# A change to a kernel

A Trainium2 kernel in raw Bass. Each change is traced through the code before it is run; then its result is given, and at the end why.

## The inputs

From the reference program:

~~~python
kernel_name = 'mk_seq_postln_d1_jaxref_r4_9dc92a'
_drawn_inputs = setup_inputs
def setup_inputs(seed: int=0):
    np.random.seed(seed)
    _w = jnp.asarray
    def _L0_attn_setup():
        import jax, jax.numpy as jnp
        import numpy as np
        D_MODEL = 256
        D_STATE = 64
        EXPAND = 2
        D_INNER = D_MODEL * EXPAND
        DT_RANK = 32
        B, L = (4, 1024)
        key = jax.random.key(seed)
        ks = jax.random.split(key, 8)
        s = lambda fan_in: 1.0 / np.sqrt(fan_in)
        return {'x': jax.random.normal(ks[0], (B, L, D_MODEL), dtype=jnp.float32), 'W_in': jax.random.uniform(ks[1], (2 * D_INNER, D_MODEL), minval=-s(D_MODEL), maxval=s(D_MODEL)), 'conv_w': jax.random.uniform(ks[2], (D_INNER, 1, 4), minval=-s(4), maxval=s(4)), 'conv_b': jax.random.uniform(ks[3], (D_INNER,), minval=-s(4), maxval=s(4)), 'W_x': jax.random.uniform(ks[4], (DT_RANK + 2 * D_STATE, D_INNER), minval=-s(D_INNER), maxval=s(D_INNER)), 'W_dt': jax.random.uniform(ks[5], (D_INNER, DT_RANK), minval=-s(DT_RANK), maxval=s(DT_RANK)), 'b_dt': jax.random.uniform(ks[6], (D_INNER,), minval=-s(DT_RANK), maxval=s(DT_RANK)), 'W_out': jax.random.uniform(ks[7], (D_MODEL, D_INNER), minval=-s(D_INNER), maxval=s(D_INNER))}
    _L0_attn_in = _L0_attn_setup()
    def _L0_ffn_setup():
        import jax, jax.numpy as jnp
        import numpy as np
        E = 16
        K = 4
        NG = 4
        TG = 2
        SCALE = 2.5
        NORM_TOPK = True
        H = 256
        I = 128
        SH_I = I * 2
        B, S = (2, 512)
        key = jax.random.key(seed)
        ks = jax.random.split(key, 9)
        def w(k, shape, fan_in):
            return jax.random.normal(k, shape, jnp.float32) * (1.0 / np.sqrt(fan_in))
        return {'hidden_states': jax.random.normal(ks[0], (B, S, H), jnp.float32), 'gate_w': w(ks[1], (E, H), H), 'gate_bias': jnp.zeros((E,), jnp.float32), 'Wg': w(ks[2], (E, I, H), H), 'Wu': w(ks[3], (E, I, H), H), 'Wd': w(ks[4], (E, H, I), I), 'Ws_g': w(ks[5], (SH_I, H), H), 'Ws_u': w(ks[6], (SH_I, H), H), 'Ws_d': w(ks[7], (H, SH_I), SH_I)}
    _L0_ffn_in = _L0_ffn_setup()
    _d = {'L0_attn_x': _L0_attn_in['x'], 'L0_attn_W_in': _L0_attn_in['W_in'], 'L0_attn_conv_w': _L0_attn_in['conv_w'], 'L0_attn_conv_b': _L0_attn_in['conv_b'], 'L0_attn_W_x': _L0_attn_in['W_x'], 'L0_attn_W_dt': _L0_attn_in['W_dt'], 'L0_attn_b_dt': _L0_attn_in['b_dt'], 'L0_attn_W_out': _L0_attn_in['W_out'], 'L0_ffn_gate_w': _L0_ffn_in['gate_w'], 'L0_ffn_gate_bias': _L0_ffn_in['gate_bias'], 'L0_ffn_Wg': _L0_ffn_in['Wg'], 'L0_ffn_Wu': _L0_ffn_in['Wu'], 'L0_ffn_Wd': _L0_ffn_in['Wd'], 'L0_ffn_Ws_g': _L0_ffn_in['Ws_g'], 'L0_ffn_Ws_u': _L0_ffn_in['Ws_u'], 'L0_ffn_Ws_d': _L0_ffn_in['Ws_d']}
    _x0 = _d['L0_attn_x']
    _d['L0_attn_x'] = jax.random.normal(jax.random.fold_in(jax.random.key(seed), 1), (2, 2048, 256), dtype=_x0.dtype)
    del _x0
    return _d
def setup_inputs(seed=0):
    import zlib
    import numpy as np
    out = dict(_drawn_inputs(seed))
    spreads = {'L0_ffn_gate_bias': (0.0, 0.1)}
    factors = {'L0_attn_W_x': 6.592, 'L0_attn_W_dt': 6.322, 'L0_attn_b_dt': 5.03}
    for name, (base, spread) in spreads.items():
        noise = np.random.default_rng([zlib.crc32(name.encode()), seed]).standard_normal(out[name].shape)
        drawn = base * np.exp(spread * noise) if base else spread * noise
        out[name] = jnp.asarray(drawn.astype(out[name].dtype))
    for name, factor in factors.items():
        out[name] = (out[name] * factor).astype(out[name].dtype)
    return out
~~~

## The kernel

This version passes the check below. Parts that the changes do not touch are left out, as marked.

~~~python
import concourse.bass as bass
from concourse import mybir
from contextlib import ExitStack
P = 128
F32 = mybir.dt.float32
F32R = mybir.dt.float32r
BF16 = mybir.dt.bfloat16
I32 = mybir.dt.int32
ALU = mybir.AluOpType
ACT = mybir.ActivationFunctionType
AX_X = mybir.AxisListType.X
EPS = 1e-5
# ... lines 13 to 18 left out
def mamba_moe(nc, x_tok, x_T, w_in_T, conv_w, conv_b, w_x_T, w_dt_T, b_dt, w_out_T,
# ... lines 20 to 24 left out
    E, _, I = wg_T.shape
    SH = ws_d_T.shape[0]
    T = 512
    NT = N // T
    SUB = T // P
    KD, KI, KS = D // P, DI // P, SH // P
# ... lines 31 to 38 left out
    EARLY = (HT * T * TOP - E * (P - 1)) // P // (SUB * RING) * SUB * RING
    NTILES = -(-(N * TOP + E * (P - 1)) // P // (SUB * RING)) * SUB * RING
    FIRST_DONE = -(-(HT * T * TOP + E * (P - 1)) // P // (SUB * RING)) * SUB * RING
    MOST_DONE = -(-((NT - 1) * T * TOP + E * (P - 1)) // P // (SUB * RING)) * SUB * RING
    LISTED = (EARLY, NTILES - EARLY)
# ... lines 44 to 48 left out
    gu_hi_buf = nc.dram_tensor("gu_hi_buf", (P, E * KD * 2 * I), F32).ap()
    d_hi_buf = nc.dram_tensor("d_hi_buf", (P, E * D), F32).ap()
    with ExitStack() as ctx:
# ... lines 52 to 55 left out
        psum = ctx.enter_context(nc.psum_tensor("psum", [P, 8, T], F32))
# ... lines 57 to 77 left out
        segs = slice(LEAD, LEAD + NSEG)
# ... lines 79 to 88 left out
        raw_gu = sb("raw_gu", [P, E, KD, 2 * I], F32, p0)
# ... lines 90 to 121 left out
        before = p1sb("before", [P, NG, NG])
# ... lines 123 to 152 left out
        ew_gu_lo = p2sb("ew_gu_lo", [P, E, KD, 2 * I], F32R)
        ew_d_lo = p2sb("ew_d_lo", [P, E, D], F32R)
        tiles_in = p2sb("tiles_in", [P, RING, SUB, ROW])
        ew_gu_hi = p2sb("ew_gu_hi", [P, E, KD, 2 * I], F32R)
        g_act = p2sb("g_act", [P, SUB, I])
# ... lines 158 to 161 left out
        e_act = p2sb("e_act", [P, SUB, I])
# ... lines 163 to 174 left out
        assert LATE_IN * TOP * D <= E * KD * 2 * I
# ... lines 176 to 178 left out
        names = """w_in_x0_in w_in_x1_in w_in_z0_in w_in_z1_in w_x_in w_dt_in w_out_in gate_in w_sgu_in w_sd_in consts_in bias_in
# ... lines 180 to 185 left out
            logit_mm logit_out gate_mm gate_sum gate_exp route_step sel_done rank_mm routed sent0 sent1 sent2
            sgu_mm ssilu h_done sd_mm res_done
            raw_in0 raw_in1 table_step table_mm table_done pad_at_done pad_ready pads_out w_high w_low w_stored gu_hi_in d_hi_in
            tile_in0 tile_in1 tile_in2 tile_in3 t_mm t_h t_l gu_mm g_silu e_mul at_mm a_h a_l y_mm
            y_evac y_id_done y_sent0_0 y_sent1_0 y_sent2_0 y_sent3_0 y_sent0_1 y_sent1_1 y_sent4_1 y_sent5_1
            y_in0 y_in1 y_in2 y_in3 y_in4 y_in5 y_in6 y_in7 y_in8 y_in9 y_in10 y_in11 y_in12 y_in13 y_in14 y_in15
            y_in16 y_in17 y_in18 y_in19 y_paired y_total
            y_used0 y_used1 y_used2 y_used3 y_paired_dve y_summed last_step cut_done
            o_bn o_agg o_norm o_ready o_done o_done_dve stored""".split()
        s = {n: sem(n) for n in names}
        def at_least_alone(eng, name, n):
            if isinstance(n, int):
                return at_least(eng, name, n)
            n = eng.to_reg(n)
            eng.wait_ge(s["ones_ready"], 1)
            eng.wait_ge(s[name], n)
        def at_least(eng, name, n):
            if isinstance(n, int) and n <= 0:
                return
            eng.wait_ge(s[name], n)
# ... lines 206 to 212 stand in the diff
            return RING * j + u, u % RING, j + u // RING, u % 2
        def table_values(eng, table, q, most):
            return nc.values_load_multi_w_load_instructions(
                table[0:1, bass.ds(SUB * q, SUB)], engines=(eng.engine,), min_val=0, max_val=most,
                skip_runtime_bounds_check_because="the table is clamped to these bounds")[1]
        def quads_done(tokens):
            return min(-(-(-(-(tokens * TOP + E * (P - 1)) // P)) // SUB), NQ)
        def is_first(j, u):
            return isinstance(j, int) and j == 0 and u == 0
        EQS, BQ = EARLY // SUB, MOST_DONE // SUB
        HQ, HB = FIRST_DONE // SUB, FIRST_DONE // SUB // RING
        NB = NTILES // SUB // RING
        HG = HT
        assert NB - HG >= HB and EARLY < FIRST_DONE
        def half_of(j, u):
            return int((j if isinstance(j, int) else j.min_val) * RING + u >= HQ)
# ... lines 229 to 235 stand in the diff
        BESIDE = SUB * HG
        LATE_BLOCKS = range(SUB * HG, SUB * 2 * HG)
        MOST_BLOCKS, LAST_BLOCKS = LATE_BLOCKS[:SUB * (HG - 1)], LATE_BLOCKS[SUB * (HG - 1):]
        DIRECT = MOST_BLOCKS[0:2]
        ON_DVE = LAST_BLOCKS[-1]
        PAIRED = [*MOST_BLOCKS[2:], *LAST_BLOCKS]
        NORMS = ((0, BESIDE), (SUB * HG, SUB * (HG + 2)), (SUB * (HG + 2), SUB * 2 * HG))
        assert max(b - a for a, b in NORMS) <= NORMED
        ACT_NORMED = SUB * (2 * HG - 1)
        STORED_AT = {3: ((0, 4),), 7: ((4, 8),), 11: ((8, 12),), 23: ((12, 16), (16, 20), (20, 24)),
                     27: ((26, 28),)}
        STORES = sum(map(len, STORED_AT.values())) + 3
        def out_slot(j, u):
            if u >= NQ - 2:
                return RING + u - (NQ - 2)
            return u % RING if half_of(j, u) == 0 else u % 2
        def y_left(eng, j, u):
            q, slot, turn, par = quad(j, u)
            if isinstance(q, int) and q < 0:
                return
# ... lines 256 to 259 left out
        def out_free(eng, j, u):
            if u >= NQ - 2:
                return
            y_left(eng, j, u - (RING if half_of(j, u) == 0 or half_of(j, u - 2) == 0 else 2))
        def results_sent(eng, h, end):
            for b in range((RING, 2)[h]):
                at_least(eng, f"y_sent{b}_{h}", 16 * SUB * (end // RING if h == 0 else (min(end, NQ - 2) - HQ) // 2))
            for q in range(NQ - 2, end):
                at_least(eng, f"y_sent{out_slot(0, q)}_{h}", 16 * SUB)
        def late_slot(b):
            return SUB + b - SUB * HG
        def sum_of(g, i):
            return psum[:, 2 * (g - HG) + i // 2, (i % 2) * D:(i % 2 + 1) * D]
        GU_COLS, D_COLS = KD * 2 * I, D
        GU_PIECES, PIECES = E * GU_COLS // WCOLS, (E * GU_COLS + E * D_COLS) // WCOLS
        def piece(i, gu, d):
            if i < GU_PIECES:
                n = WCOLS // GU_COLS
                return gu[:, i * n:(i + 1) * n, :, :].rearrange("p e k i -> p (e k i)")
            n, i = WCOLS // D_COLS, i - GU_PIECES
            return d[:, i * n:(i + 1) * n, :].rearrange("p e d -> p (e d)")
# ... lines 281 to 296 stand in the diff
        def x_bank(c):
            return c % 2
        DT_BANK = 2
        SPARE_BANK = 6
        WARM_TILES = 3
        def dt_bank(t, c):
            if c < 2:
                return 4 + c
            return c - 2 if t == NT - 1 else 4 + c if t == 0 else 2 + c
        def z_bank(c):
            return 2 + c % 2
        def win_half(i):
            return slice(i * DI // 2, (i + 1) * DI // 2)
        block = ctx.enter_context(nc.Block())
        taps = cw_taps
        @block.sync
        def _(sp_):
            def load_x(t):
                at_least(sp_, "x_hi_done", t)
                at_least(sp_, "x_lo_done", t)
# ... lines 317 to 345 left out
            for e in range(E):
                for i, w in enumerate((wg_T, wu_T)):
                    sp_.dma_start(raw_gu[:, e, :, i * I:(i + 1) * I],
# ... lines 349 to 381 left out
            at_least(sp_, "table_done", 2)
# ... lines 383 to 410 left out
            def load_tiles(j, u):
                q, slot, turn, _ = quad(j, u)
                if isinstance(q, int) and q == EQS:
                    at_least(sp_, "pads_out", 16 * (1 + E))
                    rows_sent(NT)
                    at_least(sp_, "table_done", 4)
# ... lines 417 to 423 left out
                if q - 1 == HQ + LAG:
                    results_sent(sp_, 0, HQ)
                for g, i in block_beside(q - 1):
# ... lines 427 to 437 left out
            for g, i in block_beside(NQ - 1):
                load_results(g, i, i, g + 1)
            results_sent(sp_, 1, BQ)
            at_least(sp_, "gu_mm", NQ)
# ... lines 442 to 452 left out
        def _(pool):
# ... lines 454 to 499 left out
            def send(t, blocks=range(SUB)):
                at_least_alone(pool, "routed", t + 1)
# ... lines 502 to 533 left out
            def send_results(j, u):
# ... lines 535 to 538 left out
                at_least_alone(pool, "y_evac", q + 1)
# ... lines 540 to 551 left out
        def _(pe):
# ... lines 553 to 564 left out
            def z_proj(t, c):
                if c == 0:
                    at_least(pe, "dt_lo", t)
                elif c == 1:
                    at_least(pe, "gate_sum", t - 1)
                    at_least(pe, "routed", t - 2)
# ... lines 571 to 618 left out
            def gate(t):
# ... lines 620 to 625 left out
                if t == NT - 1:
                    at_least(pe, "routed", t)
# ... lines 628 to 638 left out
            def shared_up(t, i):
                at_least(pe, "res_done", 2 * t)
                at_least(pe, "h_done", KS * t + i)
                for j in range(2):
                    c = slice(j * SH + i * P, j * SH + (i + 1) * P)
# ... lines 644 to 647 left out
            def ranks(t, logits_read):
                at_least(pe, "sel_done", t + 1)
                at_least(pe, "routed", t)
# ... lines 651 to 657 left out
                if t == NT - 1:
                    at = end
                    for b in range(CUTS[-1]):
                        n = sum(cut > b for cut in CUTS)
                        mm = pe.matmul(psum[:, 3, at + (len(CUTS) - n) * E:at + len(CUTS) * E]
# ... lines 663 to 665 left out
            def shared_down(t, blocks=range(SUB)):
                at_least(pe, "h_done", KS * (t + 1))
                for b in blocks:
                    o = psum[:, 6 + b // 2, (b % 2) * D:(b % 2 + 1) * D]
                    for c in range(KS):
                        mm = pe.matmul(o, sh[:, c, b * P:(b + 1) * P], wsd[:, c, :], start=c == 0, stop=c == KS - 1)
                    if b % 2:
                        mm.then_inc(s["sd_mm"], 1)
            def table_mm(h):
                at_least(pe, "table_step", sum(TABLE_STEPS[:h + 1]))
                if h == 0:
                    at_least(pe, "dt_lo", NT)
                for i, v in enumerate((tile_ef, tile_row)):
                    mm = pe.matmul(table_bank(h, i), v[:, :], ident[:, 0:LISTED[h]], start=True, stop=True)
                mm.then_inc(s["table_mm"], 1)
# ... lines 681 to 698 left out
            def tile(t):
                dt_out(t, range(0, 2))
                if t > 1:
                    shared_down(t - 2, range(2, SUB))
# ... lines 703 to 724 left out
                shared_down(t - 1, range(0, 2))
# ... lines 726 to 745 left out
            z_proj(0, 2)
            x_proj(0, 3)
            z_proj(0, 3)
            spin(7)
            pe.wait_ge(s["w_x_in"], 48)
            dt_in(0)
            pe.wait_ge(s["wdt_h"], 1)
            pe.wait_ge(s["wdt_l"], 1)
            pe.wait_ge(s["dt_ones"], 1)
            first_tile()
            pe.wait_ge(s["tri_ready"], 1)
            pe.wait_ge(s["ones_ready"], 1)
            pe.wait_ge(s["wsgu_h"], 1)
            pe.wait_ge(s["wsgu_l"], 1)
            pe.wait_ge(s["w_sd_in"], 16)
            for t in range(1, NT - 1):
                tile(t)
            def tile_experts(q):
                return table_values(pe, tile_e, q, E - 1)
            def turn_x(j, u, ks=range(KD)):
# ... lines 766 to 773 stand in the diff
                        at_least(pe, "halo_in", KI * NT)
                    for i in range(SUB):
                        mm = pe.transpose(x_turned(q, k)[:, i * P:(i + 1) * P],
                                          tiles_in[:, slot, i, k * P:(k + 1) * P], ident[:, :])
                    mm.then_inc(s["t_mm"], 1)
            def gate_up(j, u, experts):
                q, slot, turn, par = quad(j, u)
                if is_first(j, u):
# ... lines 782 to 792 stand in the diff
                        pe.matmul(o, t_hi[par][:, k, r], w_hi, start=k == 0, stop=False)
                        pe.matmul(o, t_hi[par][:, k, r], w_lo, start=False, stop=False)
                        mm = pe.matmul(o, t_lo[par][:, k, r], w_hi, start=False, stop=k == KD - 1)
                mm.then_inc(s["gu_mm"], 1)
            def turn_act(j, u):
                q, slot, turn, par = quad(j, u)
                at_least(pe, "e_mul", q + 1)
                at_least(pe, "a_l", q)
                for i in range(SUB):
                    mm = pe.transpose(psum[:, 4, i * P:(i + 1) * P], e_act[:, i, :], ident[:, :])
                mm.then_inc(s["at_mm"], 1)
            def down(j, u, experts):
                q, slot, turn, par = quad(j, u)
                if is_first(j, u):
                    at_least(pe, "d_hi_in", 32)
                    at_least(pe, "res_done", 2 * NT)
                at_least(pe, "a_l", q + 1)
                at_least(pe, "y_evac", q)
                for i, e in enumerate(experts):
                    o = psum[:, 6 + i // 2, (i % 2) * D:(i % 2 + 1) * D]
                    r = slice(i * P, (i + 1) * P)
                    w_hi, w_lo = (w[:, bass.ds(e, 1), :].squeeze(1) for w in (ew_d_hi, ew_d_lo))
                    pe.matmul(o, a_hi[:, r], w_hi, start=True, stop=False)
                    pe.matmul(o, a_hi[:, r], w_lo, start=False, stop=False)
                    mm = pe.matmul(o, a_lo[:, r], w_hi, start=False, stop=True)
# ... lines 818 to 852 stand in the diff
                    ranks(NT - 1, NT)
            t = NT - 1
            dt_out(t, range(KI))
            table_mm(0)
            at_least(pe, "logit_out", t)
            ranks(t - 2, t - 1)
            shared_down(t - 2, range(2, SUB))
            shared_up(t - 1, 0)
            at_least(pe, "routed", t - 1)
            gate_turn(t - 1)
            out_proj_by_pairs(t)
            at_least(pe, "table_done", 2)
            turn_x(0, 0)
            shared_up(t - 1, 1)
            transposes(t)
            shared_down(t - 1)
            ranks(t - 1, t)
            gate_up(0, 0, tile_experts(0))
            gate(t)
            turn_x(0, 1)
# ... lines 873 to 875 left out
            down(0, NQ - 1, tile_experts(NQ - 1))
            for b in LATE_BLOCKS[:-1]:
# ... lines 878 to 884 left out
                if b == LAST_BLOCKS[0]:
                    at_least(pe, "y_evac", NQ)
# ... lines 887 to 892 left out
        def _(act):
            A = nc.scalar.activation
            def split_x(t):
# ... lines 896 to 898 left out
                A(x_hi[:, :, :], xT[:, :, :], ACT.Copy).then_inc(s["x_hi_done"], 1)
            def conv_in(t, chunks):
                for c in chunks:
# ... lines 902 to 905 left out
                    A(xc[:, c, :], psum[:, x_bank(c), :], ACT.Identity, bias=cbias[:, c:c + 1],
                      scale=taps[:, c, HALO:HALO + 1]).then_inc(s["x_evac"], 1)
                    A(halo_x[:, c, :], psum[:, x_bank(c), T - HALO:T], ACT.Copy).then_inc(s["halo_in"], 1)
            def silu_z(t, chunks):
                for c in chunks:
                    at_least(act, "z_mm", KI * t + c + 1)
                    at_least(act, "m_done", KI * (t - 1) + c + 1)
                    A(zs[:, c, :], psum[:, z_bank(c), :], ACT.Silu).then_inc(s["z_evac"], 1)
            def silu_xc(t, chunks):
                for c in chunks:
                    at_least(act, "halo_added", PAIRS * t + c // 2 + 1)
                    A(xc[:, c, :], xc[:, c, :], ACT.Silu).then_inc(s["xc_done"], 1)
            def dt_high(t):
                at_least(act, "wx_mm", t + 1)
                at_least(act, "wdt_mm", KI * t)
                A(dt[0:3 * R, :], psum[0:3 * R, DT_BANK, :], ACT.Copy).then_inc(s["dt_hi"], 1)
            def abs_part(t, chunks):
                for c in chunks:
                    at_least(act, "wdt_mm", KI * t + c + 1)
                    at_least(act, "y_done", PAIRS * t)
                    A(sp[:, c, :], psum[:, dt_bank(t, c), :], ACT.Abs).then_inc(s["abs_done"], 1)
            def log_part(t, chunks):
                for c in chunks:
                    at_least(act, "abs_done", KI * t + c + 1)
                    A(sp[:, c, :], sp[:, c, :], ACT.Exp, scale=-1.0).then_inc(s["exp_done"], 1)
                for c in chunks:
                    at_least(act, "exp_done", KI * t + c + 1)
                    A(sp[:, c, :], sp[:, c, :], ACT.Ln, bias=1.0).then_inc(s["ln_done"], 1)
            def normalize(t):
# ... lines 935 to 937 left out
                for b in range(SUB):
                    A(row[t % ROWS][:, b, 0:D], xtok[:, b, :], ACT.Identity, bias=shift[:, b:b + 1],
                      scale=rstd[:, b:b + 1]).then_inc(s["x1_done"], 1)
            def x1T_high(t):
                at_least(act, "sgu_mm", KS * t)
                at_least(act, "logit_mm", t)
                for k in range(KD):
                    at_least(act, "xt_mm", KD * t + k + 1)
                    A(x1T_hi[:, k, :], psum[:, 4 + k, :], ACT.Copy).then_inc(s["x1T_h"], 1)
            def gate_out(t):
                at_least(act, "logit_mm", t + 1)
                A(logits[:, :], psum[0:2 * E, 3, :], ACT.Copy).then_inc(s["logit_out"], 1)
            def gate_exp(t):
                at_least(act, "gate_sum", t + 1)
                A(score[:, :, :], score[:, :, :], ACT.Exp, scale=-1.0).then_inc(s["gate_exp"], 1)
            def shared_silu(t, i):
                at_least(act, "sgu_mm", KS * t + i + 1)
                A(sg[:, i, :], psum[:, 6, :], ACT.Silu).then_inc(s["ssilu"], 1)
            def shared_weights_high():
                act.wait_ge(s["w_sgu_in"], 32)
                A(wsgu_hi[:, :, :], wsgu_f, ACT.Copy).then_inc(s["wsgu_h"], 1)
            def weights_high(i):
# ... lines 960 to 965 left out
                A(w_hi_now[:, :], piece(i, raw_gu, raw_d), ACT.Copy).then_inc(s["w_high"], 1)
# ... lines 967 to 981 left out
            def tile(t, more=True):
                gate_out(t - 1)
# ... lines 984 to 988 left out
                gate_exp(t - 1)
# ... lines 990 to 992 left out
                shared_silu(t - 1, 0)
# ... lines 994 to 999 left out
                shared_silu(t - 1, 1)
# ... lines 1001 to 1018 left out
            for i in range(2):
                for name, c in ((f"w_in_x{i}_in", win_half(i)), (f"w_in_z{i}_in", win_half(2 + i))):
                    act.wait_ge(s[name], 16)
                    A(win_hi[:, :, c], win_f[:, :, c], ACT.Copy).then_inc(s["win_h"], 1)
# ... lines 1023 to 1029 left out
            A(wdt[:, :], wdt_f, ACT.Copy).then_inc(s["wdt_h"], 1)
            silu_xc(0, range(0, 2))
            conv_in(0, range(3, KI))
            silu_z(0, range(3, KI))
            split_x(1)
            silu_xc(0, range(2, KI))
            dt_high(0)
            act.wait_ge(s["gate_in"], 16)
            A(gw_hi, gw[:, :, :], ACT.Copy).then_inc(s["gw_h"], 1)
            act.wait_ge(s["win_l"], 4)
            act.wait_ge(s["wdt_l"], 1)
            nc.scalar.preload_act_table_set("natural_log_exp_and_others")
            first_tile()
            act.wait_ge(s["wsgu_l"], 1)
            for t in range(1, NT - 1):
                tile(t, t < NT - 2)
            def x_high(j, u, k):
                q, slot, turn, par = quad(j, u)
                at_least(act, "t_mm", KD * q + k + 1)
                at_least(act, "gu_mm", q - 1)
                A(t_hi[par][:, k, :], x_turned(q, k), ACT.Copy).then_inc(s["t_h"], 1)
            def gate_silu(j, u):
# ... lines 1052 to 1058 stand in the diff
                at_least(act, "at_mm", q + 1)
                at_least(act, "y_mm", q)
                A(a_hi[:, :], psum[:, 4, :], ACT.Copy).then_inc(s["a_h"], 1)
            def result(j, u):
                q, slot, turn, par = quad(j, u)
                at_least(act, "y_mm", q + 1)
                out_free(act, j, u)
                at_least(act, "y_id_done", 2 * SUB * (q + 1))
                for i in range(SUB):
                    ins = A(y_out[out_slot(j, u)][:, i, :], psum[:, 6 + i // 2, (i % 2) * D:(i % 2 + 1) * D], ACT.Copy,
                            scale=y_w[:, q % IDS, i:i + 1])
                ins.then_inc(s["y_evac"], 1)
            def result_rows(j, u):
                q, slot, turn, par = quad(j, u)
                y_left(act, j, u - IDS)
                for i, e in enumerate(table_values(act, tile_e, q, E - 1)):
                    A(y_ids[:, q % IDS, i:i + 1], tiles_in[:, slot, i, bass.ds(D + E + e, 1)], ACT.Copy) \
                     .then_inc(s["y_id_done"], 1)
                    A(y_w[:, q % IDS, i:i + 1], tiles_in[:, slot, i, bass.ds(D + e, 1)], ACT.Copy) \
                     .then_inc(s["y_id_done"], 1)
            def store(first, end):
                at_least(act, "o_done", end)
                act.dma_start(out.rearrange("(n p) d -> p n d", p=P)[:, first:end, :],
                              res[:, first:end, :]).then_inc(s["stored"], 16)
            def out_norm(k):
                first, end = NORMS[k]
                at_least(act, "o_ready", k + 1)
                for b in range(first, min(end, ACT_NORMED)):
                    g, i = b // SUB, b % SUB
                    A(res[:, b, :], sum_of(g, i) if g >= HG else res[:, b, :], ACT.Identity,
                      bias=o_shift[k % 2][:, b - first:b - first + 1],
                      scale=o_rstd[k % 2][:, b - first:b - first + 1]).then_inc(s["o_done"], 1)
                    if b == NORMS[1][1] - 1:
                        for late in LAST_BLOCKS:
                            at_least(act, f"y_in{late_slot(late)}", 16)
                    for a, z in STORED_AT.get(b, ()):
# ... lines 1095 to 1134 stand in the diff
            log_part(t, range(0, 2))
            abs_part(t, range(2, KI))
            log_part(t, range(2, KI))
            gate_exp(t - 1)
            shared_silu(t - 1, 0)
            at_least(act, "wout_mm", 2 * NT)
            at_least(act, "w_stored", 16 * PIECES)
            at_least(act, "w_low", PIECES)
            for k in range(KD):
                x_high(0, 0, k)
            shared_silu(t - 1, 1)
# ... lines 1146 to 1153 stand in the diff
        @block.vector
        def _(dve):
            V = nc.vector
            def f32(ap):
                return ap.bitcast(F32)
            def inverse_root(v, half_bits, y, z, h, name, n):
                def then(ins):
                    nonlocal n
                    n = n + 1
                    ins.then_inc(s[name], 1)
                    dve.wait_ge(s[name], n)
                then(V.tensor_scalar(half_bits, v.bitcast(I32), 1, None, ALU.arith_shift_right))
                then(V.tensor_scalar(y.bitcast(I32), half_bits, -1.0, RSQRT_MAGIC, ALU.mult, ALU.add))
                then(V.scalar_tensor_tensor(z, v, -0.5, y, ALU.mult, ALU.mult))
                then(V.tensor_tensor(h, z, y, ALU.mult))
                V.scalar_tensor_tensor(z, h, 1.5, z, ALU.add, ALU.mult).then_inc(s[name], 1)
                n = n + 1
                then(V.scalar_tensor_tensor(y, h, 1.5, y, ALU.add, ALU.mult))
                then(V.tensor_tensor(h, z, y, ALU.mult))
                then(V.tensor_scalar(z, h, 1.5, 2.5, ALU.mult, ALU.add))
# ... lines 1174 to 1186 left out
            def conv_halo(t, i):
                at_least(dve, "conv_step", HALO * (KI * t + 2 * i + 2))
                at_least(dve, "halo_done", t + 1)
                c = slice(2 * i, 2 * i + 2)
# ... lines 1191 to 1196 left out
            def softplus(t, i):
                c = slice(2 * i, 2 * i + 2)
# ... lines 1199 to 1242 left out
            def shared_act(t, i):
                at_least(dve, "ssilu", KS * t + i + 1)
                at_least(dve, "sd_mm", 2 * t)
                V.tensor_tensor(sh[:, i, :], sg[:, i, :], psum[:, 7, :], ALU.mult).then_inc(s["h_done"], 1)
            def residual(t):
                at_least(dve, "x1_done", SUB * (t + 1))
                for h in range(2):
                    at_least(dve, "sd_mm", 2 * t + h + 1)
                    V.scalar_tensor_tensor(res[:, bass.ds(t * SUB + 2 * h, 2), :], row[t % ROWS][:, 2 * h:2 * h + 2, 0:D], 2.0,
                                           psum[:, 6 + h, :].rearrange("p (b d) -> p b d", d=D),
                                           ALU.mult, ALU.add).then_inc(s["res_done"], 1)
# ... lines 1254 to 1262 left out
            def gate_logits(t):
                dve.wait_ge(s["gate_mm"], t + 1)
                V.tensor_reduce(score[:, :, :], psum[:, 3, 0:2 * SUB * E].rearrange("p (b i e) -> p b e i", i=2, e=E),
                                axis=AX_X, op=ALU.add).then_inc(s["gate_sum"], 1)
            def route(t):
                done[0] = 0
                dve.wait_ge(s["gate_exp"], t + 1)
# ... lines 1270 to 1321 left out
            def place(t):
# ... lines 1323 to 1328 left out
                if t == NT - 1:
                    at = (3 * SUB + 1) * E
                    V.tensor_tensor(cut_counts[:, :, :], before_t.to_broadcast([P, len(CUTS), E]),
                                    psum[:, 3, at:at + len(CUTS) * E].rearrange("p (b e) -> p b e", e=E), ALU.add) \
# ... lines 1333 to 1337 left out
                V.tensor_scalar(row_id[t % ROWS][:, :, :], pos8[:, :, 0:TOP], 1.0, None, ALU.subtract).then_inc(s["routed"], 1)
# ... lines 1339 to 1359 left out
            def second_sizes():
                V.tensor_copy(pad_at[:, :], counts[0:1, NT, :]).then_inc(s["pad_at_done"], 1)
                at_least(dve, "table_mm", 1)
# ... lines 1363 to 1373 left out
                first = slice(LEAD, LEAD + E)
# ... lines 1375 to 1402 left out
            def table_out(h):
                at_least(dve, "table_mm", h + 1)
                for i, v in enumerate((tile_e, tile_at)):
                    first = sum(LISTED[:h])
                    V.tensor_copy(v[:, first:first + LISTED[h]], table_bank(h, i)).then_inc(s["table_done"], 1)
# ... lines 1408 to 1427 left out
            def tile(t, more=True):
                softplus(t, 0)
                if t > 1:
                    residual(t - 2)
                gate_logits(t - 1)
# ... lines 1433 to 1440 left out
                shared_act(t - 1, 0)
# ... lines 1442 to 1454 left out
                shared_act(t - 1, 1)
# ... lines 1456 to 1492 left out
            low, bias = slice(2 * R, 3 * R), slice(3 * R, KDT)
            V.tensor_tensor(wdt_f[bias, :], wdt_f[bias, :], f32(wdt[bias, :]), ALU.subtract).then_inc(s["wdt_step"], 1)
            V.tensor_scalar(wdt[bias, :], f32(wdt[bias, :]), ident[bias, 3 * R:3 * R + 1], None, ALU.mult) \
             .then_inc(s["wdt_step"], 1)
            dve.wait_ge(s["wdt_step"], 2)
            V.scalar_tensor_tensor(wdt[bias, :], wdt_f[bias, :], ident[bias, 3 * R + 1:3 * R + 2], f32(wdt[bias, :]),
                                   ALU.mult, ALU.add).then_inc(s["wdt_step"], 1)
            dve.wait_ge(s["wdt_step"], 3)
            V.tensor_tensor(wdt[low, :], wdt_f[low, :], f32(wdt[low, :]), ALU.subtract).then_inc(s["wdt_l"], 1)
            dt_low(0)
            dve.wait_ge(s["gw_h"], 1)
            V.tensor_tensor(gw_lo, gw[:, :, :], f32(gw_hi), ALU.subtract).then_inc(s["gw_l"], 1)
            dve.wait_ge(s["before_ready"], 1)
            dve.wait_ge(s["const_ready"], 3)
            dve.wait_ge(s["bias_in"], 16)
            dve.wait_ge(s["pre_zero"], 4)
            first_tile()
            for t in range(1, NT - 1):
                tile(t, t < NT - 2)
            def turned_low(j, u, k):
                q, slot, turn, par = quad(j, u)
                at_least(dve, "t_h", KD * q + k + 1)
                V.tensor_tensor(t_lo[par][:, k, :], x_turned(q, k), f32(t_hi[par][:, k, :]), ALU.subtract) \
# ... lines 1516 to 1522 stand in the diff
            def act_low(j, u):
                q, slot, turn, par = quad(j, u)
                at_least(dve, "a_h", q + 1)
                V.tensor_tensor(a_lo[:, :], psum[:, 4, :], f32(a_hi[:, :]), ALU.subtract).then_inc(s["a_l"], 1)
            def block_sum(g, i, u, n):
                x2 = res[:, bass.ds(SUB * g + i, 1), :].squeeze(1)
                y = y_in[u]
                at_least(dve, f"y_in{u}", 16 * n)
                V.tensor_tensor(y[:, 0:2, :], y[:, 0:2, :], y[:, 2:4, :], ALU.add).then_inc(s["y_paired_dve"], 1)
                at_least(dve, "y_paired_dve", SUB * g + i + 1)
                V.tensor_tensor(y[:, 0, :], y[:, 0, :], y[:, 1, :], ALU.add).then_inc(s["y_summed"], 1)
                at_least(dve, "y_summed", SUB * g + i + 1)
                V.tensor_tensor(x2, x2, y[:, 0, :], ALU.add).then_inc(s[f"y_used{u}"], 1)
                at_least_alone(dve, f"y_used{u}", n)
                b = SUB * g + i
                V.bn_stats(o_stats[:, b, :], x2).then_inc(s["o_bn"], 1)
            def aggregate(k, blocks):
                first = NORMS[k][0]
                for b in blocks:
                    at_least(dve, "o_bn", b + 1)
# ... lines 1543 to 1549 left out
                dve.wait_ge(s["o_norm"], steps + 1)
                if k >= 2:
                    at_least(dve, "o_done", NORMS[k - 2][1])
                rstd, shift = o_rstd[k % 2][:, 0:n], o_shift[k % 2][:, 0:n]
                inverse_root(o_var[:, 0:n], o_half_bits[:, 0:n], rstd, o_root_z[:, 0:n], o_root_h[:, 0:n],
                             "o_norm", steps + 1)
                V.scalar_tensor_tensor(shift, o_mv[:, 0:n, 0], -1.0, rstd, ALU.mult, ALU.mult) \
                 .then_inc(s["o_ready"], 1)
            def late(q):
                if q == LATE_GATE:
                    route(NT - 1)
                if q == LATE_GATE + 1:
                    pick(NT - 1)
                if q == LATE_GATE + 2:
                    choose(NT - 1)
                if q == LATE_RANKS:
                    place(NT - 1)
                if q == LATE_TABLE - 2:
                    second_sizes()
                if q == LATE_TABLE - 1:
# ... lines 1570 to 1604 stand in the diff
            place(t - 2)
            softplus(t, 0)
            gate_logits(t - 1)
            softplus(t, 1)
            for i in PIECES_OF[TABLE_TILE - 1]:
                weights_low(i)
            route(t - 1)
            shared_act(t - 1, 0)
            pick(t - 1)
            norm_in(t, range(0, 2))
            layer_norm(t)
            shared_act(t - 1, 1)
            at_least(dve, "w_stored", 16 * PIECES)
            for k in range(KD):
                turned_low(0, 0, k)
            choose(t - 1)
            x1T_low(t)
            place(t - 1)
            residual(t - 1)
            each_quad(iteration)
# ... lines 1625 to 1710 left out
~~~

## The check

Each version is built for the chip and then run in the instruction-level simulator with its race detector on. The run must end, and the outputs must be finite and agree with the reference within bounds. A version can fail by a data race, a semaphore race, a deadlock, NaN or inf, wrong values, a read of memory that it has not written, or a refusal by the build. The simulator fills memory that was never written with NaN and refuses most reads of bytes that still belong to an earlier tile.

## Change 1, to the kernel above

~~~diff
--- before.py
+++ after.py
@@ -206,7 +206,7 @@
         TABLE_STEPS = (10, 35)
         def table_bank(h, i):
             at = (3 * SUB + 1) * E + i * LISTED[h]
-            return psum[0:1, (2, 4)[h], at:at + LISTED[h]]
+            return psum[0:1, (2, 3)[h], at:at + LISTED[h]]
         NORM_STEPS = 11
         NQ = NTILES // SUB
         def quad(j, u):
@@ -229,7 +229,7 @@
         def each_quad(iteration):
             for q in range(NQ):
                 iteration(0, q)
-        LAG = 5
+        LAG = 4
         def block_beside(q):
             n = q - HQ - LAG
             return [(b // SUB, b % SUB) for b in range(BESIDE) if b * (NQ - HQ - LAG) // BESIDE == n]
@@ -281,16 +281,13 @@
         RAW_FIRST = E // 2
         PIECES_OF = [(0, 1, 2, 3), (4, 5, 6, 7), (8,), (9,), (10,), (11,)] + [()] * (NT - 6)
         assert sum(map(len, PIECES_OF)) == PIECES
-        def up_bank(q):
-            return 0 if q <= DEEP or (q - DEEP) % 2 == 0 else 2
+        UP = slice(0, 2)
         def x_turned(q, k):
-            if q >= DEEP + 2:
-                return psum[:, 5, :]
             return psum[:, 2 if k == 0 else 1 if q == 0 else 5, :]
         TABLE_TILE = HT + 2
         GU_FREE, D_FREE = (5, 13), 8
         LATE_GATE, LATE_RANKS, LATE_SENDS, LATE_TABLE = 0, 3, 3, 6
-        DEEP = 5
+        SETTLED = 5
         PADS_AT = (9, 10, 11, 11)
         HALO_STEPS = 5
         PAIRS = KI // 2
@@ -766,8 +763,6 @@
                 q, slot, turn, par = quad(j, u)
                 at_least(pe, f"tile_in{slot}", 16 * SUB * (turn + 1))
                 for k in ks:
-                    if q >= DEEP + 2:
-                        at_least(pe, "t_l", KD * q + k)
                     at_least(pe, "t_l", KD * (q - 1) + k + 1)
                     if is_first(j, u):
                         at_least(pe, "conv_step", HALO * KI * NT)
@@ -782,11 +777,9 @@
                     at_least(pe, "gu_hi_in", 48)
                     at_least(pe, "w_low", PIECES)
                 at_least(pe, "t_l", KD * (q + 1))
-                at_least(pe, "e_mul", q if q <= DEEP else q - 1)
-                if q == DEEP + 1:
-                    at_least(pe, "routed", NT)
+                at_least(pe, "e_mul", q)
                 for i, e in enumerate(experts):
-                    o = psum[:, up_bank(q) + i // 2, (i % 2) * 2 * I:(i % 2 + 1) * 2 * I]
+                    o = psum[:, UP.start + i // 2, (i % 2) * 2 * I:(i % 2 + 1) * 2 * I]
                     r = slice(i * P, (i + 1) * P)
                     for k in range(KD):
                         w_hi, w_lo = (w[:, bass.ds(e, 1), k, :].squeeze(1) for w in (ew_gu_hi, ew_gu_lo))
@@ -818,35 +811,18 @@
                 mm.then_inc(s["y_mm"], 1)
             def iteration(j, u):
                 q = u
-                if q < DEEP:
+                if q + 2 < NQ:
                     turn_x(j, u + 2)
-                    if q == 1:
-                        shared_down(NT - 1)
-                    if q >= 1:
-                        down(j, u - 1, tile_experts(q - 1))
-                    experts = tile_experts(q + 1)
-                    turn_act(j, u)
+                if q == 1:
+                    shared_down(NT - 1)
+                if q >= 1:
+                    down(j, u - 1, tile_experts(q - 1))
+                experts = tile_experts(q + 1) if q + 1 < NQ else None
+                turn_act(j, u)
+                if q == LATE_TABLE:
+                    table_mm(1)
+                if q + 1 < NQ:
                     gate_up(j, u + 1, experts)
-                else:
-                    if q + 2 < NQ:
-                        turn_x(j, u + 2, range(0, 1))
-                    if q + 1 < NQ:
-                        gate_up(j, u + 1, tile_experts(q + 1))
-                    if q == LATE_TABLE:
-                        at_least(pe, "a_l", q)
-                        table_mm(1)
-                    experts = tile_experts(q - 1)
-                    if q + 1 == NQ:
-                        turn_act(j, u)
-                    at_least(pe, "a_l", q)
-                    at_least(pe, "y_evac", q - 1)
-                    if q + 2 < NQ:
-                        turn_x(j, u + 2, range(1, KD))
-                    down(j, u - 1, experts)
-                    if q == LATE_TABLE:
-                        at_least(pe, "table_done", 4)
-                    if q + 1 < NQ:
-                        turn_act(j, u)
                 if q == 0:
                     shared_up(NT - 1, 1)
                 if q == LATE_RANKS:
@@ -1052,7 +1028,7 @@
                 q, slot, turn, par = quad(j, u)
                 at_least(act, "gu_mm", q + 1)
                 at_least(act, "e_mul", q)
-                A(g_act[:, :, :], psum[:, up_bank(q):up_bank(q) + 2, :].rearrange("p a (b i) -> p (a b) i", i=2 * I)[:, :, 0:I],
+                A(g_act[:, :, :], psum[:, UP, :].rearrange("p a (b i) -> p (a b) i", i=2 * I)[:, :, 0:I],
                   ACT.Silu).then_inc(s["g_silu"], 1)
             def act_high(j, u):
                 q, slot, turn, par = quad(j, u)
@@ -1095,40 +1071,28 @@
                         store(a, z)
             def iteration(j, u):
                 q = u
-                if q < DEEP:
-                    gate_silu(j, u)
-                    if q == 0:
-                        gate_out(NT - 1)
-                        for k in range(KD):
-                            x_high(j, u + 1, k)
-                        shared_silu(NT - 1, 0)
+                gate_silu(j, u)
+                if q == 0:
+                    gate_out(NT - 1)
+                    for k in range(KD):
+                        x_high(j, u + 1, k)
+                    shared_silu(NT - 1, 0)
+                if q + 2 < NQ:
                     for k in range(KD):
                         x_high(j, u + 2, k)
+                if q < SETTLED:
                     if q >= 1:
                         result(j, u - 1)
                     act_high(j, u)
                     result_rows(j, u)
-                    if q == 0:
-                        shared_silu(NT - 1, 1)
-                    if q == LATE_GATE:
-                        gate_exp(NT - 1)
                 else:
-                    if q == DEEP:
-                        gate_silu(j, u)
-                    else:
-                        act_high(j, u - 1)
-                    if q + 2 < NQ:
-                        x_high(j, u + 2, 0)
-                    if q > DEEP:
-                        result(j, u - 2)
-                    if q == DEEP:
-                        result_rows(j, u)
-                    if q + 1 < NQ:
-                        result_rows(j, u + 1)
-                    if q + 1 < NQ:
-                        gate_silu(j, u + 1)
-                    if q + 2 < NQ:
-                        x_high(j, u + 2, 1)
+                    result_rows(j, u)
+                    act_high(j, u)
+                    result(j, u - 1)
+                if q == 0:
+                    shared_silu(NT - 1, 1)
+                if q == LATE_GATE:
+                    gate_exp(NT - 1)
             t = NT - 1
             gate_out(t - 1)
             abs_part(t, range(0, 2))
@@ -1146,8 +1110,6 @@
             normalize(t)
             x1T_high(t)
             each_quad(iteration)
-            act_high(0, NQ - 1)
-            result(0, NQ - 2)
             result(0, NQ - 1)
             for k in range(len(NORMS)):
                 out_norm(k)
@@ -1516,7 +1478,7 @@
                  .then_inc(s["t_l"], 1)
             def weigh(j, u):
                 q, slot, turn, par = quad(j, u)
-                up = psum[:, up_bank(q):up_bank(q) + 2, :].rearrange("p a (b i) -> p (a b) i", i=2 * I)
+                up = psum[:, UP, :].rearrange("p a (b i) -> p (a b) i", i=2 * I)
                 at_least(dve, "g_silu", q + 1)
                 at_least(dve, "at_mm", q)
                 V.tensor_tensor(e_act[:, :, :], g_act[:, :, :], up[:, :, I:2 * I], ALU.mult).then_inc(s["e_mul"], 1)
@@ -1570,35 +1532,28 @@
                     second_rows()
                 if q == LATE_TABLE:
                     table_out(1)
-                for g, i in block_beside(q):
+            def sums(q, part):
+                for g, i in block_beside(q)[part]:
                     block_sum(g, i, i, g + 1)
             def iteration(j, u):
                 q = u
                 weigh(j, u)
-                if q < DEEP:
-                    if q == 0:
-                        for k in range(KD):
-                            turned_low(j, u + 1, k)
-                        gate_logits(NT - 1)
-                        shared_act(NT - 1, 0)
-                    if q == 1:
-                        residual(NT - 1)
+                if q == 0:
+                    for k in range(KD):
+                        turned_low(j, u + 1, k)
+                    gate_logits(NT - 1)
+                    shared_act(NT - 1, 0)
+                if q == 1:
+                    residual(NT - 1)
+                if q + 2 < NQ:
                     for k in range(KD):
                         turned_low(j, u + 2, k)
-                    act_low(j, u)
-                    if q == 0:
-                        shared_act(NT - 1, 1)
-                    late(q)
-                else:
-                    if q > DEEP:
-                        act_low(j, u - 1)
-                    if q + 1 == NQ:
-                        act_low(j, u)
-                    if q + 2 < NQ:
-                        turned_low(j, u + 2, 0)
-                    late(q)
-                    if q + 2 < NQ:
-                        turned_low(j, u + 2, 1)
+                sums(q, slice(0, -1))
+                act_low(j, u)
+                if q == 0:
+                    shared_act(NT - 1, 1)
+                late(q)
+                sums(q, slice(-1, None))
             t = NT - 1
             table_out(0)
             residual(t - 2)
~~~

### Trace

1. The hunks, in order.
- `table_bank(1, i)`: PSUM bank 4 becomes bank 3, columns from `(3*SUB+1)*E`.
- `LAG` 5 → 4: schedule of `block_beside`, and the SP gate `q - 1 == HQ + LAG`.
- `up_bank` becomes fixed banks 0–1 (`UP`); `x_turned` stays at banks 2 and 5 for late quads; `DEEP` goes and `SETTLED = 5` arrives.
- PE `turn_x` and `gate_up`: drop an extra `t_l` wait and `routed, NT`; `e_mul` is `q` throughout.
- PE `iteration`: one order for all quads; the waits `a_l`, `y_evac` and `table_done, 4` in the old branch go.
- ACT `gate_silu` bank; ACT `iteration` and its tail.
- DVE `weigh` bank; block sums split around `act_low`; `act_low` always for quad q.

2. Constants. SUB = 4, RING = 4, E = 16, TOP = 4, N = 4096, NT = 8. `STORED_AT` reaches block 28 plus a tail, and `NB - HG >= HB` agrees with HT = HG = 4. EARLY = (8192 − 2032)//128 = 48, so EQS = 12. NTILES = 144, NQ = 36. FIRST_DONE = 80, HQ = 20. LISTED = (48, 96).

3. Table bank 3. Columns run from 208 to 208 + 192 = 400, inside 512. Could they hit live ranks or cut counts at column 208? `place(7)` reads bank 3 on DVE in `late(3)`. `table_mm(1)` waits for `table_step` 45, which comes from DVE work placed at quads 4 and 5. The interior of those functions is left out, but they follow `place(7)` on the same queue, which the Trainium skill's PSUM page calls strict FIFO. The passing `result` also puts one increment on the last of four ACT instructions, so later completion stands for earlier completion on such a queue. ACT's `gate_out(7)` read precedes `ranks` through the gating chain. Both table matmuls use `start=True, stop=True`; no accumulation group is open in bank 3, so clearing its bits harms nothing.

4. The removed `routed, NT` guarded gate_up(6) when it wrote banks 2–3. gate_up now writes 0–1, so that guard has nothing left to protect there; step 3 covers bank 3.

5. The removed `at_least(pe, "table_done", 4)` raises a question: does PE read `tile_e` entries 48 and up before `table_out(1)` writes them? The first such read is `tile_experts(12)`, in PE iteration 11. Iteration 10 ran `turn_x(12)`, waiting for `tile_in0` ≥ 16·4·4. Those DMAs are issued after SP's `q == EQS` branch: `at_least(sp_, "table_done", 4)`. The chain closes. ACT reads the entries in `result_rows(12)`, after `x_high(12)` waited for `t_mm`, which follows the same tile.

6. PE trips. At q = 0: turn_x(2), turn_act(0), gate_up(1), as before. At q = 6: turn_x(8) needs t_l 15 and 16 (turned_low(7), DVE iteration 5); down(5) needs a_l 6 and y_evac 5; turn_act(6) needs e_mul 7 and a_l 6; then table_mm(1); gate_up(7) needs t_l 16 and e_mul 7. DVE iteration 6 runs weigh(6), turned_low(8), act_low(6), then `table_out(1)`, waiting for table_mm 2. Nothing ahead of table_mm(1) on PE needs that copy, so no cycle. At q = 35: turn_x and gate_up are skipped, `experts` is None and unused, turn_act(35) runs, then down(35) after the loop.

7. PSUM reuse, quad by quad.
- Banks 0–1: gate_up(q+1) waits for e_mul q+1, so weigh(q), and gate_silu(q) before it, have read.
- Banks 2 and 5: `at_least(pe, "t_l", KD * (q - 1) + k + 1)` inside turn_x orders the new transpose after turned_low of the previous quad, which itself follows x_high. That covers dropping the extra wait for the shared bank 5.
- Bank 4: `a_l, q` before turn_act(q).
- Banks 6–7: `y_evac, q` in down.

8. SBUF reuse. x_high(q+2) overwrites `t_hi[par]` after gu_mm q+1, i.e. after gate_up(q); turned_low(q+2) inherits that through t_h. `a_hi` for q is written after y_mm q; `a_lo` follows through a_h. `e_act` is guarded by `at_mm, q`, and `g_act` by `e_mul, q`.

9. ACT trips. At q = 4: result(3), act_high(4), result_rows(4). At q = 5: result_rows(5), act_high(5), result(4). At q = 35: result(34), then the tail's result(35); every quad occurs once. result(q−1) waits for `y_id_done` 8q, already reached. Does the earlier result_rows(q) block itself? It waits for quad q − IDS to have been sent; result(q−2) is already issued, so IDS ≥ 2 suffices. The old order put result_rows(q+1) directly after result(q−2), needing IDS ≥ 3, so the passing value is enough.

10. Could SP's load of tile 12, which waits for `pads_out`, form a cycle with Pool? Pool's order is left out. Previously result(q−2) followed x_high(q+2, 0), so result r needed tile r+4; now result r follows x_high(r+3). Pool's `y_evac` waits depend on fewer tiles than before, so the change adds no dependence here.

11. LAG = 4. `block_beside(q)` has n = q − 24 and `b * 12 // 16`: q = 24 gives blocks 0 and 1, q = 25 gives 2, q = 27 gives 4 and 5, q = 35 gives 15. All 16 appear once. `slice(0, -1)` plus `slice(-1, None)` covers one, two or zero blocks, in the same rising order the `y_paired_dve` counts need.

12. Does a sum ahead of act_low(24) hang? It needs y_in0, issued by SP in load_tiles(25) after results_sent(0, 20), hence result(19), ACT iteration 20. Tile 25's slot was used by tile 21, whose rows are read in ACT iteration 21. Neither needs DVE iteration 24. PE wants tile 25 in iteration 23, also after result(19). For block 4 at q = 27, the slot was released by block 0 at q = 24. SP's exact slot waits are left out.

13. End. The left-out waits before the late sums cannot be read. down(35) waits for a_l 36; act_low(35) follows every DVE read of banks 0–5 on the FIFO, and ACT's reads precede those through semaphores. Banks 6–7 have the printed `y_evac, NQ`.

14. Forecast: no fault is found in the printed lines. The riskiest access is PE's read of late `tile_e` entries without its own wait; SP's `table_done` 4 ahead of the tile 12 load closes it. Bank 3 for the second table is next, closed by `table_step`. The version should pass; the residue is the left-out SP and Pool lines.

Verdict before the run: it passes the check (chance of passing: 85 in 100).

### Result

The version passed the check. It also gave the right result on a Trainium2 chip.

## Why change 1 passed

A near version deadlocked:

~~~text
DeadlockException: Deadlock detected!
simulate(): machine quiescent with 13 timeline(s) still parked — deadlock:
  Core 0: DVE waits for an instruction of its own.
  Core 0: DVE is stuck at I-16046 (TensorTensor, kernel.py:1495): y_paired_dve (Sem245) is 1 and must be >= 2. DVE I-16054 (TensorTensor, kernel.py:1493) would add 1, but comes 4 instructions after this wait, on the same engine; 14 more instructions would add to it.
[cut]
~~~

From that version to this one:

~~~diff
--- before.py
+++ after.py
@@ -1549,10 +1549,10 @@
                     for k in range(KD):
                         turned_low(j, u + 2, k)
-                sums(q, slice(1, None))
+                sums(q, slice(0, -1))
                 act_low(j, u)
                 if q == 0:
                     shared_act(NT - 1, 1)
                 late(q)
-                sums(q, slice(0, 1))
+                sums(q, slice(-1, None))
             t = NT - 1
             table_out(0)
~~~

The place most easily broken is the split of a quad's block sums around `act_low`. `block_sum` counts by block number, not by calls: after its first add it runs `at_least(dve, "y_paired_dve", SUB * g + i + 1)`, and `y_summed` is awaited likewise. Each block adds one, so the blocks must run in rising order on DVE.

With `LAG = 4`, `b * 12 // 16` puts blocks 0 and 1 in quad 24. `sums(q, slice(0, -1))` runs block 0 before `act_low`, and `sums(q, slice(-1, None))` runs block 1 after `late(q)`. A quad with one block runs it in the second call; none is lost or doubled. The kernel before the change kept the order with a single loop, `for g, i in block_beside(q)`.

The near version ran `slice(1, None)` first. Block 1 then made the only increment and waited for 2, while block 0's increment stood behind it on the same engine. The message says this: `y_paired_dve` "is 1 and must be >= 2", with the missing increment "4 instructions after this wait, on the same engine". Its "14 more instructions" are blocks 2 to 15. Quad 24 is inferred from the schedule; the message names no quad. The rule comes from the code's counts, and the message confirms it.

The trace in hindsight. The forecast was right. Step 11 decided it: it lists two of the four two-block quads (24 and 27, not 30 and 33) and closes with "in the same rising order the `y_paired_dve` counts need", which is what the near version broke. Step 14 nevertheless ranks the late `tile_e` read as riskiest, and does not mention the block order.

Steps 3, 10, 12 and 13 rested partly on left-out lines: the interior of the table and gate functions, Pool's order, SP's slot waits and the waits before the late sums. The pass settles these doubts for the simulator's run: no deadlock and no race came up there. Step 9's IDS of at least 3 is inferred from the old order, since its value is not printed.

To carry over. When a loop of sums is split around other work on one in-order engine, and each sum waits for a count computed from its block number, check that the two slices still issue the blocks in rising order in every trip that holds two.
